# A change to a kernel

A Trainium2 kernel in raw Bass. Each change is traced through the code before it is run; then its result is given, and at the end why.

## The inputs

From the reference program:

~~~python
kernel_name = 'mk_adaln_d1_jaxref_r8_c929d4'
~~~

The reference program's inputs, by name, type and shape:

~~~text
L0_attn_x: float32 [16, 256, 128]
L0_attn_ln1_w: float32 [128]
L0_attn_Wq: float32 [128, 128]
L0_attn_Wk: float32 [128, 128]
L0_attn_Wv: float32 [128, 128]
L0_attn_rel_bias: float32 [32, 16]
L0_attn_scale: float32 [16]
L0_attn_Wo: float32 [128, 128]
L0_attn_ln2_w: float32 [128]
L0_attn_W1: float32 [128, 512]
L0_attn_W2: float32 [512, 128]
L0_ffn_gate_w: float32 [32, 128]
L0_ffn_w1: float32 [32, 128, 96]
L0_ffn_w3: float32 [32, 128, 96]
L0_ffn_w2: float32 [32, 96, 128]
L0_ffn_e_bias: float32 [32]
L0_c: float32 [16, 128]
L0_wmod: float32 [128, 768]
~~~

## The kernel

This version passes the check below. Parts that the changes do not touch are left out, as marked.

~~~python
from contextlib import ExitStack
import numpy as np
import concourse.bass as bass
from concourse import mybir
ALU = mybir.AluOpType
ACT = mybir.ActivationFunctionType
F32 = mybir.dt.float32
BF16 = mybir.dt.bfloat16
I32 = mybir.dt.int32
U32 = mybir.dt.uint32
AX_X = mybir.AxisListType.X
RMAX = bass.bass_isa.ReduceOp.max
P = 128
NB, SEQ, D = 16, 256, 128
TPB = SEQ // P
NT = NB * TPB
H, HD = 16, 8
HID = 512
NBUCKET, MAXDIST = 32, 128
NE, TOPK, INNER = 32, 4, 96
LN_EPS, RMS_EPS, KQ_EPS = 1e-5, 1e-6, 1e-6
MASKED = -1e30
SAFE = 80.0
RL = 3 * P
UNITS = H // 2
HW = SEQ + P
UW = 2 * HW
SLOT = 64
REGION = NB * SEQ + P
DUMMY = NE * REGION
# ... lines 31 to 36 stand in the diff
    out = np.zeros((NBUCKET, RL), np.float32)
    exact = NBUCKET // 2
    for d in range(1, SEQ):
# ... lines 40 to 46 left out
def build(nc, x, ln1_w, Wq, Wk, Wv, rel_bias, scale, Wo, ln2_w, W1, W2, gate_w, w1, w3, w2, e_bias, c, wmod,
          onehot, out):
    ctx = ExitStack()
    with ctx:
        def sb(name, shape, dt=F32):
            return ctx.enter_context(nc.sbuf_tensor(name, shape, dt))
        def sem(name):
# ... lines 54 to 61 left out
        ident = sb("ident", [P, P])
        identb = sb("identb", [P, P], BF16)
        tri = sb("tri", [P, P], BF16)
        onesb = sb("onesb", [P, P], BF16)
# ... lines 66 to 70 left out
        w1s = sb("w1s", [P, HID])
        w2s = sb("w2s", [P, HID // P, D])
# ... lines 73 to 75 left out
        gateT = sb("gateT", [P, NE])
# ... lines 77 to 87 left out
        modb = sb("modb", [P, NB, 4, D])
        X = sb("X", [P, NT, D])
        Y = sb("Y", [P, NT, D])
# ... lines 91 to 93 left out
        stats = sb("stats", [P, NT, 6])
        mean = sb("mean", [P, NT])
        var = sb("var", [P, NT])
        rstd = sb("rstd", [P, NT])
        st1 = sb("st1", [P, NT])
        st2 = sb("st2", [P, NT])
        XH = sb("XH", [P, TPB, D])
# ... lines 101 to 109 left out
        NARG = 2 * TPB * H + TPB
        arg = sb("arg", [P, NARG])
        rs = sb("rs", [P, NARG])
        nt1 = sb("nt1", [P, NARG])
        nt2 = sb("nt2", [P, NARG])
        em = sb("em", [P, TPB])
        L = [sb(f"L{i}", [P, UW]) for i in range(2)]
        LM = sb("LM", [P, UW])
        PR = [sb(f"PR{i}", [P, UW]) for i in range(4)]
        YT = sb("YT", [P, H // 4, SEQ])
        rden = sb("rden", [P, TPB, H])
        YN = sb("YN", [P, TPB, D])
        YNT = sb("YNT", [P, SEQ])
        mT = [YT[:, 2 * i, :] for i in range(2)]
        YS = [YT[:, 2 * i + 1, :].rearrange("p (t d) -> p t d", t=TPB) for i in range(2)]
        hid = [sb(f"hid{i}", [P, HID // P, SEQ]) for i in range(2)]
        zt = XH
        hid_flat = [hid[i][:, :, :].rearrange("p c t -> p (c t)") for i in range(2)]
        mrow = hid_flat[1][0:NB, 0:4 * D].rearrange("b (m d) -> b m d", m=4)
# ... lines 129 to 136 stand in the diff
        top = sb("top", [P, TPB, 8])
        topi = sb("topi", [P, TPB, 8], U32)
        OH = sb("OH", [P, TPB, TOPK, NE])
        OHT = sb("OHT", [P, TPB, TOPK, NE])
        maskb = sb("maskb", [P, TPB, NE], BF16)
        seen = sb("seen", [P, NE], BF16)
# ... lines 143 to 149 stand in the diff
        cnt = sb("cnt", [P, NE])
        cnti = sb("cnti", [P, NE], I32)
        ntile = sb("ntile", [P, NE])
# ... lines 153 to 156 left out
        ge2 = sb("ge2", [P, 2, NE])
        tv = sb("tv", [P, 4])
        treg = sb("treg", [1, 4, P], I32)
# ... lines 160 to 166 stand in the diff
        aa = [QKN[:, 0:XG * INNER], QKR[:, 0:XG * INNER]]
        aT = [hid[1][:, 0:2, :].rearrange("p a b -> p (a b)"), YT[:, 2:4, :].rearrange("p a b -> p (a b)")]
        yo = [hid[1][:, 2:4, :].rearrange("p a b -> p (a b)"), YT[:, 0:2, :].rearrange("p a b -> p (a b)")]
        gidx = [sb(f"gidx{i}", [P, TOPK], I32) for i in range(2)]
        G = [SLOTS[:, i, :, :].rearrange("p a b -> p (a b)").bitcast(F32)[:, 0:TOPK * D]
             .rearrange("p (k d) -> p k d", k=TOPK) for i in range(2)]
        acc = [sb(f"acc{i}", [P, D]) for i in range(2)]
        PS = ctx.enter_context(nc.psum_tensor("PS", [P, 8, 512], F32))
        names = """ld_c ld_x ld_w ld_b ld_e pool_c pool_s pool_n credit
            sc_act sc_dve sc_pe md_pe md_dve wr_mod ld_mod gt_pe gt_dve dr_pe dr_dve wr_dist rep_dist ld_bias bias0
            dve_s ln_ready flag_ready x_stats
            xh_ready xt_done hT_ready qkv_done sq_done ss_ready rs_done v_ready qn_done parts slots_ready qkt_done
# ... lines 179 to 185 stand in the diff
        s = {n: sem(n) for n in names}
        block = ctx.enter_context(nc.Block())
        def bank(b, n=512, m=0):
            return PS[:, b, m:m + n]
        def settle(eng):
            eng.sem_inc(s["settled"], 1)
        class Steps:
            def __init__(self, eng, name, start=0, alone=False):
                self.eng, self.sem, self.n, self.at, self.alone = eng, s[name], start, 0, alone
            def __call__(self, ins):
                ins.then_inc(self.sem, 1)
                self.n += 1
                return ins
            def wait(self):
                self.eng.wait_ge(self.sem, self.at + self.n)
                if self.alone:
                    settle(self.eng)
        def rsqrt(eng, step, y, a, t1, t2, fused=True):
            step(eng.tensor_scalar(y.bitcast(I32), a.bitcast(I32), -0.5, float(0x5f3759df), ALU.mult, ALU.add))
            for _ in range(3):
                step.wait()
                step(eng.tensor_tensor(t1, y, y, ALU.mult))
                step.wait()
                if fused:
                    step(eng.scalar_tensor_tensor(t2, t1, -0.5, a, ALU.mult, ALU.mult))
                    step.wait()
                    last = step(eng.scalar_tensor_tensor(y, t2, 1.5, y, ALU.add, ALU.mult))
                else:
                    step(eng.tensor_tensor(t2, t1, a, ALU.mult))
                    step.wait()
                    step(eng.tensor_scalar(t1, t2, -0.5, 1.5, ALU.mult, ALU.add))
# ... lines 217 to 240 stand in the diff
            return tok(buf, b, t).rearrange("p a d -> p (a d)")
        @block.sync
        def _(sp):
            for dst, src in ((csb[:, :], c), ):
                sp.dma_start(dst, src).then_inc(s["ld_c"], 16)
            sp.dma_start(modb[:, 0:2, :, :].rearrange("p a b d -> p (a b d)")[:, 0:6 * D], wmod).then_inc(s["ld_c"], 16)
            sp.dma_start(relb[:, :], rel_bias).then_inc(s["ld_b"], 16)
            sp.dma_start(oneh[:, :], onehot).then_inc(s["ld_b"], 16)
            sp.dma_start(scol[:, :], scale.rearrange("(h a) -> h a", a=1)).then_inc(s["ld_b"], 16)
            sp.dma_start(srow[:, :], scale.rearrange("(a h) -> a h", a=1).to_broadcast([P, H])).then_inc(s["ld_b"], 16)
            xv = x.rearrange("b (t p) d -> p (b t) d", p=P)
            for i in range(4):
                sp.dma_start(X[:, i * 8:(i + 1) * 8, :], xv[:, i * 8:(i + 1) * 8, :]).then_inc(s["ld_x"], 16)
            for dst, src in ((wqkv[:, 0:D], Wq), (wqkv[:, D:2 * D], Wk), (wqkv[:, 2 * D:], Wv), (wo[:, :], Wo),
                             (w1s[:, :], W1), (w2s[:, :, :], W2.rearrange("(c p) d -> p c d", p=P)),
                             (ln1[:, :], ln1_w.rearrange("(p a) -> p a", a=1)),
                             (ln2[:, :], ln2_w.rearrange("(p a) -> p a", a=1)), (gate[:, :], gate_w),
                             (ebias[:, :], e_bias.rearrange("(a e) -> a e", a=1).to_broadcast([P, NE])),
                             (w2e[:, :, :], w2.rearrange("e i d -> i e d"))):
                sp.dma_start(dst, src).then_inc(s["ld_w"], 16)
# ... lines 261 to 263 left out
            sp.dma_start(dist_rep, dist_row.rearrange("h (a l) -> h a l", a=1).to_broadcast([H, P, RL])).then_inc(s["rep_dist"], 16)
            sp.wait_ge(s["rep_dist"], 16)
            for h in range(H):
                for n, w in ((0, SEQ), (1, P)):
                    src = bass.AP(dist_rep.tensor, h * P * RL + P - 1, [[RL - 1, P], [1, w]])
                    at = (h % 2) * HW + (SEQ if n else 0)
                    sp.dma_start(BIAS[:, h // 2, at:at + w], src).then_inc(s["ld_bias"], 16)
# ... lines 271 to 281 left out
            sp.dma_start(xs[DUMMY:DUMMY + P, :], zeros).then_inc(s["zero_done"], 16)
            sp.wait_ge(s["rows_ready"], 1)
            with sp.Fori(0, NE) as e:
                row = sp.value_load(rowi[0:1, bass.ds(e, 1)], min_val=0, max_val=DUMMY - P)
                sp.dma_start(xs[bass.ds(row, P), :], zeros).then_inc(s["zero_done"], 16)
            sp.wait_ge(s["zero_done"], 16 * (NE + 1))
            sp.wait_ge(s["scat0"], 16 * NT * TOPK // 2)
            sp.wait_ge(s["scat1"], 16 * NT * TOPK // 2)
            sp.wait_ge(s["t_ready"], 1)
            rows_of = treg[0:1, 2:4, :].rearrange("p a b -> p (a b)")
            def load_pair(i, buf):
                rows = load_many(mybir.EngineType.SP, rows_of, i * XG, DUMMY)
                for j in range(2 * XG):
                    sp.dma_start(xg[buf + j // XG][:, (j % XG) * P:(j % XG + 1) * P],
                                 xs[bass.ds(rows[j], P), :]).then_inc(s[f"x_rows{buf + j // XG}"], 16)
# ... lines 297 to 312 left out
            for par in range(2):
                sp.wait_ge(s[f"ost{par}"], 16 + 16 * NT // 2)
        @block.gpsimd
        def _(pool):
# ... lines 317 to 342 left out
            pool.sem_inc(s["hr_ready"], 2)
# ... lines 344 to 368 left out
            def row_max(b, units):
                with pool.If(big == 1):
                    for u in units:
                        pool.wait_ge(s["g_in"], b * UNITS + u + 1)
                        settle(pool)
                        pool.partition_all_reduce(LM[:, :], L[u % 2][:, :], P, RMAX).then_inc(s["g_max"], 1)
# ... lines 375 to 383 left out
            sequence(0, 0)
            with pool.Fori(0, (NB - 2) // 2) as two:
                b = two * 2 + 1
# ... lines 387 to 403 stand in the diff
                    pool.wait_ge(s["y_ev"], i + par + 1 + 2)
                    settle(pool)
                    pool.dma_start(ys[bass.ds((i + par) * XG * P, XG * P), :].rearrange("(j p) d -> p j d", p=P),
                                   yo[par].rearrange("p (j d) -> p j d", j=XG)).then_inc(s["yst"], 16)
                    pool.wait_ge(s["yst"], 16 * (i + par) + 16)
                    pool.sem_inc(s["y_free"], 1)
            pool.wait_ge(s["pos_all"], 1)
            with pool.Fori(0, NT // 2) as two:
                n = two * 2
                for par in range(2):
                    pool.wait_ge(s["g_free"], n + par + 1)
                    settle(pool)
                    pool.tensor_copy(gidx[par][:, :], POS[:, bass.ds((n + par) * TOPK, TOPK)]).then_inc(s["pool_g"], 1)
                    pool.wait_ge(s["pool_g"], n + par + 1)
                    settle(pool)
                    for k in range(TOPK):
                        pool.indirect_dma_start(out=G[par][:, k, :], out_offset=None, in_=ys,
                                                in_offset=bass.IndirectOffsetOnAxis(ap=gidx[par][:, k:k + 1], axis=0)
                                                ).then_inc(s[f"gsem{par}"], 16)
        @block.scalar
        def _(act):
            act.sem_inc(s["qkt_act"], 2)
            act.sem_inc(s["exp_done"], 2)
            act.sem_inc(s["ynt_ready"], 1)
            act.sem_inc(s["y_ready"], 1)
            act.wait_ge(s["ld_c"], 32)
            act.activation(cth[:, :], csb[:, :], ACT.Tanh, scale=0.5).then_inc(s["sc_act"], 1)
            def make_hT(b, par):
# ... lines 432 to 435 left out
                act.activation(hsq[:, :], bank(CTX, SEQ, SEQ), ACT.Square, bias=c0, scale=a).then_inc(s["hT_ready"], 1)
# ... lines 437 to 448 left out
            def qk_half(b, par, qk):
                act.wait_ge(s["qkt_done"], b * 4 + 2 * qk + 1)
                act.activation(QKT[par][:, qk, :, 0:P], bank(PRE).bitcast(BF16).rearrange("p (u t) -> p u t", u=UNITS),
                               ACT.Copy).then_inc(s["qkt_act"], 1)
            def exp(b, u):
# ... lines 454 to 456 left out
                act.activation(PR[u % 4][:, :], L[u % 2][:, :], ACT.Exp).then_inc(s["exp_done"], 1)
            def context(b, half):
                act.wait_ge(s["pv_done"], b * 4 + 2 * half + 2 + 2)
                act.activation(YT[:, 2 * half:2 * half + 2, :].rearrange("p g t -> p (g t)"), bank(CTX + half),
                               ACT.Copy).then_inc(s["yt_ready"], 1)
            def yn_T(b):
                act.wait_ge(s["o4_done"], b + 1)
                act.activation(YNT[:, :], bank(CTX, SEQ), ACT.Copy).then_inc(s["ynt_ready"], 1)
            def y_out(b):
                act.wait_ge(s["o5_done"], b + 1 + 2)
                act.activation(tok(Y, b, 0, TPB), bank(CTX + 1, SEQ).rearrange("p (t d) -> p t d", t=TPB),
                               ACT.Copy).then_inc(s["y_ready"], 1)
# ... lines 469 to 501 left out
            sequence(0, 0, first=True)
            with act.Fori(0, (NB - 4) // 2) as two:
                b = two * 2 + 1
                sequence(b, 1)
                sequence(b + 1, 0)
            sequence(NB - 3, 1)
            sequence(NB - 2, 0, last_two=True)
# ... lines 509 to 531 stand in the diff
                act.activation(sg[par].rearrange("p (a b i) -> p a b i", a=2, b=2),
                               PS[:, 2 + 2 * par:4 + 2 * par, 0:4 * INNER]
                               .rearrange("p a (b g i) -> p a b g i", b=2, g=2)[:, :, :, 0, :],
                               ACT.Silu).then_inc(s["sg_act"], 1)
            def a_T(i, par):
                act.wait_ge(s["at_pe"], i + 1)
                act.wait_ge(s["y_pe"], i + 1)
                act.activation(aT[par][0:INNER, :], PS[0:INNER, 2 + 2 * par, :], ACT.Copy).then_inc(s["at_act"], 1)
            act.sem_inc(s["at_act"], 2)
            with act.Fori(0, XSTEPS // 2) as two:
                i = two * 2
# ... lines 543 to 547 left out
        def _(pe):
            pe.sem_inc(s["pv_done"], 2)
            pe.sem_inc(s["o5_done"], 2)
            pe.sem_inc(s["xt_done"], 1)
            pe.wait_ge(s["pool_c"], 1)
            pe.wait_ge(s["sc_dve"], 1)
            pe.transpose(bank(0, NB), cth[:, :], ident[0:NB, 0:NB]).then_inc(s["sc_pe"], 1)
# ... lines 555 to 558 left out
            pe.matmul(PS[0:NB, 2, :], scT[:, :], wm[:, 2 * D:6 * D], start=True, stop=True).then_inc(s["md_pe"], 1)
# ... lines 560 to 562 left out
            pe.transpose(bank(4, NE), gate[:, :], ident[0:NE, 0:NE]).then_inc(s["gt_pe"], 1)
# ... lines 564 to 592 left out
            def scores(b, par, u):
# ... lines 594 to 597 left out
                at = S_A if u % 2 == 0 else S_B
# ... lines 599 to 669 left out
            x_T(0, first=True)
# ... lines 671 to 675 left out
            sequence(0, 0, first=True)
            with pe.Fori(0, (NB - 4) // 2) as two:
                b = two * 2 + 1
# ... lines 679 to 681 left out
            sequence(NB - 2, 0, last_two=True)
            sequence(NB - 1, 1, last=True, last_two=True)
            ctx_T(NB - 1)
# ... lines 685 to 731 stand in the diff
            for j in range(4):
                last = pe.matmul(PS[0:1, 1, j * P:(j + 1) * P], tv[:, j:j + 1], ident[:, :], start=True, stop=True)
            last.then_inc(s["tv_pe"], 1)
# ... lines 735 to 738 left out
            def rows_T(i, buf, turn):
                pe.wait_ge(s[f"x_rows{buf}"], 16 * XG * (turn + 1))
                pe.wait_ge(s["xt_ev"], i + 1)
                for j in range(XG):
                    last = pe.transpose(bank(buf % 2, P, j * P), xg[buf][:, j * P:(j + 1) * P], ident[:, :])
                last.then_inc(s["xt_pe"], 1)
            def gate_up(i, par, experts):
# ... lines 746 to 748 left out
                settle(pe)
# ... lines 750 to 760 left out
            def down(i, par, experts):
# ... lines 762 to 764 left out
                for j, e in enumerate(experts):
                    last = pe.matmul(bank(6 + par, P, j * P), aT[par][0:INNER, j * P:(j + 1) * P], w2f[:, bass.ds(e * D, D)],
                                     start=True, stop=True)
                last.then_inc(s["y_pe"], 1)
            pe.sem_inc(s["y_pe"], 2)
            rows_T(0, 0, 0)
            rows_T(1, 1, 0)
            with pe.Fori(0, XSTEPS // 4) as four:
# ... lines 773 to 781 left out
                        down(i + par, par, ex[par * XG:(par + 1) * XG])
        @block.vector
        def _(dve):
# ... lines 785 to 791 stand in the diff
            dve.sem_inc(s["y_free"], 2)
            dve.sem_inc(s["g_free"], 2)
            for n in range(2):
                dve.sem_inc(s[f"ost{n}"], 16)
# ... lines 796 to 830 left out
            dve.tensor_copy(gateT[:, :], bank(4, NE)).then_inc(s["gt_dve"], 1)
# ... lines 832 to 851 left out
            dve.sem_inc(s["x_stats"], 1)
# ... lines 853 to 881 left out
            def split(b):
# ... lines 883 to 890 left out
                dve.tensor_tensor(qr[0], qn[0], slot(0, 0)[:, :, 0, :], ALU.subtract).then_inc(s["parts"], 1)
                dve.wait_ge(s["parts"], b * 6 + 2)
                dve.tensor_tensor(qr[1], qn[1], slot(1, 1)[:, :, 0, :], ALU.subtract).then_inc(s["parts"], 1)
# ... lines 894 to 907 left out
            def add(b, u):
# ... lines 909 to 911 left out
                at = S_A if u % 2 == 0 else S_B
# ... lines 913 to 915 left out
                with dve.If(big == 1):
# ... lines 917 to 920 left out
                    dve.tensor_tensor(m[:, :, P:SEQ], m[:, :, P:SEQ], m[:, :, SEQ:], ALU.max).then_inc(s["g_dve"], 1)
                    dve.wait_ge(s["g_dve"], b * UNITS + u + 1)
                    dve.tensor_tensor(v[:, :, 0:SEQ], v[:, :, 0:SEQ], m[:, :, 0:SEQ], ALU.subtract)
                    dve.tensor_tensor(v[:, :, SEQ:], v[:, :, SEQ:], m[:, :, P:SEQ], ALU.subtract).then_inc(s["l_ready"], 1)
                with dve.Else():
                    plus_bias().then_inc(s["l_ready"], 1)
            def normalize(b):
# ... lines 928 to 931 left out
                dve.tensor_tensor(YN[:, :, :].rearrange("p t (h d) -> p t h d", d=HD), v[:, :, :, 0:HD],
                                  rden[:, :, :].unsqueeze(3).to_broadcast([P, TPB, H, HD]), ALU.mult).then_inc(s["o3_done"], 1)
# ... lines 934 to 960 left out
            sequence(0, 0, first=True)
            with dve.Fori(0, (NB - 4) // 2) as two:
                b = two * 2 + 1
# ... lines 964 to 970 left out
            row_stats(dve, st, Y)
            mean_var(dve, st)
            st.wait()
            st(dve.tensor_tensor(st1[:, :], mean[:, :], mean[:, :], ALU.mult))
            st.wait()
            st(dve.scalar_tensor_tensor(var[:, :], st1[:, :], RMS_EPS, var[:, :], ALU.add, ALU.add))
            st.wait()
# ... lines 978 to 1032 stand in the diff
                step(dve.tensor_tensor(sel[:, :, :], score[:, :, :], ebias[:, :].unsqueeze(1).to_broadcast([P, TPB, NE]), ALU.add))
                step.wait()
                settle(dve)
# ... lines 1036 to 1038 left out
                step.wait()
                settle(dve)
                for t in range(TPB):
# ... lines 1042 to 1052 stand in the diff
                dve.tensor_reduce(maskb[:, :, :], OH[:, :, :, :].rearrange("p t k e -> p t e k"), AX_X, ALU.max
                                  ).then_inc(s["r_mask"], 1)
                dve.tensor_scalar(IDX[:, bass.ds(b * TPB * TOPK, TPB * TOPK)], ids, 0.0, None, ALU.add)
                step(dve.tensor_tensor(OHT[:, :, :, :], OH[:, :, :, :],
                                       score[:, :, :].unsqueeze(2).to_broadcast([P, TPB, TOPK, NE]), ALU.mult))
                step.wait()
                step(dve.tensor_reduce(rk[:, :], oht, AX_X, ALU.add))
                step.wait()
                step(dve.tensor_reduce(wsum[:, :], rk[:, :].rearrange("p (t k) -> p t k", t=TPB), AX_X, ALU.add))
                step.wait()
                step(dve.reciprocal(wsum[:, :], wsum[:, :]))
                step.wait()
# ... lines 1065 to 1089 stand in the diff
            dve.scalar_tensor_tensor(rowi[:, :], iota_e[0:1, :], float(REGION), cnt[0:1, :], ALU.mult, ALU.add
                                     ).then_inc(s["rows_ready"], 1)
            st(dve.tensor_scalar(cnti[:, :], cnt[:, :], float(P - 1), None, ALU.add))
# ... lines 1093 to 1099 left out
            st(dve.tensor_tensor(tstart[:, :], tend[:, :], ntile[:, :], ALU.subtract))
# ... lines 1101 to 1104 left out
            st(dve.tensor_tensor(ge2[:, :, :], ge[:, :, :], ntile[:, :].unsqueeze(1).to_broadcast([P, 2, NE]), ALU.mult))
            st(dve.tensor_reduce(tv[:, 0:2], ge[:, :, :], AX_X, ALU.add))
# ... lines 1107 to 1116 left out
            dve.tensor_scalar(tv[:, 0:2], tv[:, 0:2], float(NE - 1), None, ALU.min).then_inc(s["tv_ready"], 1)
# ... lines 1118 to 1155 left out
            with dve.Fori(0, NT // 2) as two:
                n2 = two * 2
                for par in range(2):
                    n = n2 + par
                    dve.wait_ge(s[f"gsem{par}"], n2 * (TOPK * 8) + 16 * TOPK)
# ... lines 1161 to 1168 left out
                    dve.sem_inc(s["g_free"], 1)
# ... lines 1170 to 1196 left out
~~~

## The check

Each version is built for the chip and then run in the instruction-level simulator with its race detector on. The run must end, and the outputs must be finite and agree with the reference within bounds. A version can fail by a data race, a semaphore race, a deadlock, NaN or inf, wrong values, a read of memory that it has not written, or a refusal by the build. The simulator fills memory that was never written with NaN and refuses most reads of bytes that still belong to an earlier tile.

## Change 1, to the kernel above

~~~diff
--- before.py
+++ after.py
@@ -31,6 +31,7 @@
 XTILES = NT * TOPK + NE
 XG = 4
 XSTEPS = XTILES // XG
+GROUP = 4
 S_A, S_B = 0, 2
 PRE, CTX = 4, 6
 def bucket_one_hot():
@@ -129,8 +130,8 @@
         mtmp = hid_flat[1][0:NB, 4 * D:6 * D].rearrange("b (m d) -> b m d", m=2)
         oneh = hid_flat[0][0:NBUCKET, 0:RL]
         drow = hid_flat[0][0:H, RL:2 * RL]
-        H2 = [hid[i][:, 0, :].rearrange("p (t d) -> p t d", t=TPB) for i in range(2)]
-        H2T = [hid[i][:, 1, :] for i in range(2)]
+        H2 = [PR[i][:, 0:SEQ].rearrange("p (t d) -> p t d", t=TPB) for i in range(GROUP)]
+        H2T = [PR[i][:, SEQ:2 * SEQ] for i in range(2)]
         th = sb("th", [P, TPB, NE])
         score = sb("score", [P, TPB, NE])
         sel = sb("sel", [P, TPB, NE])
@@ -143,7 +144,11 @@
         rank = sb("rank", [P, TPB, NE])
         rk = sb("rk", [P, TPB * TOPK])
         wsum = sb("wsum", [P, TPB])
-        posi = [sb(f"posi{i}", [P, TPB * TOPK], I32) for i in range(2)]
+        posi = [sb(f"posi{i}", [P, TPB * TOPK], I32) for i in range(GROUP)]
+        mean_g = sb("mean_g", [P, GROUP * TPB])
+        rstd_g = sb("rstd_g", [P, GROUP * TPB])
+        var_g = sb("var_g", [P, GROUP * TPB])
+        tg = [sb(f"tg{i}", [P, GROUP * TPB]) for i in range(3)]
         IDX = sb("IDX", [P, NT * TOPK])
         RK = sb("RK", [P, NT * TOPK])
         WT = sb("WT", [P, NT * TOPK])
@@ -160,7 +165,7 @@
         rowi = sb("rowi", [1, NE], I32)
         POS = sb("POS", [P, NT * TOPK], I32)
         BIG = V[0][:, :, :, :].rearrange("p t h s -> p (t h s)")
-        zeros = hid[0][:, 2, 0:P]
+        zeros = L[0][:, 0:P]
         xg = [PR[i][:, 0:XG * P] for i in range(4)]
         xgT = [V[1][:, i, :, :].rearrange("p h s -> p (h s)") for i in range(2)]
         sg = [L[i][:, 0:XG * INNER] for i in range(2)]
@@ -179,7 +184,7 @@
             qkt_act qkt_dve qk_done l_ready g_max g_in g_dve exp_done pv_done yt_ready o2_done o3_done o4_done
             ynt_ready o5_done y_ready
             c_s ys_staged m_t m_tev m_hid relu_act relu_dve m_z z_done x_done
-            r_s h2_ready r_t r_tev r_lg r_th r_mask r_rank r_evac pos_ready
+            m_s rt_s rg_s h2_free h2_ready r_t r_tev r_lg r_th r_mask r_rank r_evac pos_ready
             d_s cnt_pe zero_ready zero_done x_meta x_rows0 x_rows1 x_rows2 x_rows3 sc_done tv_pe tv_ready rows_ready t_ready w_free
             xt_pe xt_ev gu_pe sg_act a_dve at_pe at_act y_pe y_ev yst y_free pos_all settled hr_ready
             idx_in gsem0 gsem1 acc_s acc_ready g_free ost0 ost1 e_s scat0 scat1 pool_g""".split()
@@ -217,24 +222,23 @@
                     step.wait()
                     last = step(eng.tensor_tensor(y, y, t1, ALU.mult))
             return last
-        def mean_var(dve, step):
+        def mean_var(dve, step, n=NT, mean=mean, var=var, tmp=rstd, st1=st1, st2=st2):
             step.wait()
-            step(dve.tensor_tensor(st1[:, :], stats[:, :, 1], stats[:, :, 4], ALU.add))
-            step(dve.tensor_tensor(st2[:, :], stats[:, :, 1], stats[:, :, 4], ALU.subtract))
-            step(dve.tensor_tensor(rstd[:, :], stats[:, :, 2], stats[:, :, 5], ALU.add))
+            step(dve.tensor_tensor(st1[:, 0:n], stats[:, 0:n, 1], stats[:, 0:n, 4], ALU.add))
+            step(dve.tensor_tensor(st2[:, 0:n], stats[:, 0:n, 1], stats[:, 0:n, 4], ALU.subtract))
+            step(dve.tensor_tensor(tmp[:, 0:n], stats[:, 0:n, 2], stats[:, 0:n, 5], ALU.add))
             step.wait()
-            step(dve.tensor_scalar(mean[:, :], st1[:, :], 0.5, None, ALU.mult))
-            step(dve.scalar_tensor_tensor(st2[:, :], st2[:, :], 0.25, st2[:, :], ALU.mult, ALU.mult))
+            step(dve.tensor_scalar(mean[:, 0:n], st1[:, 0:n], 0.5, None, ALU.mult))
+            step(dve.scalar_tensor_tensor(st2[:, 0:n], st2[:, 0:n], 0.25, st2[:, 0:n], ALU.mult, ALU.mult))
             step.wait()
-            step(dve.scalar_tensor_tensor(var[:, :], rstd[:, :], 1.0 / D, st2[:, :], ALU.mult, ALU.add))
+            step(dve.scalar_tensor_tensor(var[:, 0:n], tmp[:, 0:n], 1.0 / D, st2[:, 0:n], ALU.mult, ALU.add))
         def load_many(engine, table, at, top):
             return nc.values_load_multi_w_load_instructions(table[:, bass.ds(at, 8)], engines=[engine], min_val=0,
                                                             max_val=top)[1]
         def row_stats(dve, step, src):
-            with dve.Fori(0, NT) as n:
-                dve.bn_stats(stats[:, bass.ds(n, 1), :].rearrange("p a s -> p (a s)"),
-                             src[:, bass.ds(n, 1), :].rearrange("p a d -> p (a d)")).then_inc(step.sem, 1)
-            step.n += NT
+            for n in range(NT):
+                last = dve.bn_stats(stats[:, n, :], src[:, n, :])
+            step(last)
         def tok(buf, b, t=0, n=1):
             return buf[:, bass.ds(b * TPB + t, n), :]
         def tok1(buf, b, t):
@@ -387,17 +391,24 @@
                 sequence(b, 1)
                 sequence(b + 1, 0)
             sequence(NB - 1, 1, last=True)
-            with pool.Fori(0, NB // 2) as two:
-                b = two * 2
-                for par in range(2):
-                    pool.wait_ge(s["pos_ready"], b + par + 1)
+            def scatter(g, first=False):
+                for j in range(GROUP):
+                    b = g * GROUP + j
+                    pool.wait_ge(s["pos_ready"], b + 1)
                     settle(pool)
                     for t in range(TPB):
                         for k in range(TOPK):
                             pool.indirect_dma_start(
                                 out=xs, out_offset=bass.IndirectOffsetOnAxis(
-                                    ap=posi[par][:, t * TOPK + k:t * TOPK + k + 1], axis=0),
-                                in_=H2[par][:, t, :], in_offset=None).then_inc(s[f"scat{par}"], 16)
+                                    ap=posi[j][:, t * TOPK + k:t * TOPK + k + 1], axis=0),
+                                in_=H2[j][:, t, :], in_offset=None).then_inc(s[f"scat{j % 2}"], 16)
+                    if not first or j > 0:
+                        pool.wait_ge(s[f"scat{(j + 1) % 2}"], (g * GROUP + j + 1) // 2 * (TPB * TOPK * 16))
+                        pool.sem_inc(s["h2_free"], 1)
+            pool.sem_inc(s["h2_free"], GROUP)
+            scatter(0, first=True)
+            with pool.Fori(1, NB // GROUP) as g:
+                scatter(g)
             with pool.Fori(0, XSTEPS // 2) as two:
                 i = two * 2
                 for par in range(2):
@@ -509,23 +520,27 @@
             sequence(NB - 1, 1, last=True, last_two=True)
             yn_T(NB - 1)
             y_out(NB - 1)
-            with act.Fori(0, NB // 2) as two:
-                b = two * 2
-                for par in range(2):
-                    act.wait_ge(s["m_t"], b + par + 1)
-                    act.activation(mT[par], bank(par, SEQ), ACT.Copy).then_inc(s["m_tev"], 1)
-                for par in range(2):
-                    act.wait_ge(s["m_hid"], b + par + 1)
-                    act.activation(hid[par][:, 0:2, :].rearrange("p c t -> p (c t)"), bank(2 + 2 * par),
-                                   ACT.Relu).then_inc(s["relu_act"], 1)
-            with act.Fori(0, NB // 2) as two:
-                b = two * 2
-                for par in range(2):
-                    act.wait_ge(s["r_t"], b + par + 1)
-                    act.activation(H2T[par], bank(4 * par, SEQ), ACT.Copy).then_inc(s["r_tev"], 1)
-                    act.wait_ge(s["r_lg"], b + par + 1)
-                    act.activation(th[:, :, :].rearrange("p t e -> p (t e)"), bank(4 * par + 1, TPB * NE),
-                                   ACT.Tanh, scale=0.5).then_inc(s["r_th"], 1)
+            def group(g, mlp=True, route=True):
+                for j in range(GROUP):
+                    m, r, par = g * GROUP + j, (g - 1) * GROUP + j, j % 2
+                    if mlp:
+                        act.wait_ge(s["m_t"], m + 1)
+                        act.activation(mT[par], bank(0, SEQ), ACT.Copy).then_inc(s["m_tev"], 1)
+                    if route:
+                        act.wait_ge(s["r_t"], r + 1)
+                        act.activation(H2T[par], bank(4, SEQ), ACT.Copy).then_inc(s["r_tev"], 1)
+                    if mlp:
+                        act.wait_ge(s["m_hid"], m + 1)
+                        act.activation(hid[par][:, 0:2, :].rearrange("p c t -> p (c t)"), bank(1),
+                                       ACT.Relu).then_inc(s["relu_act"], 1)
+                    if route:
+                        act.wait_ge(s["r_lg"], r + 1)
+                        act.activation(th[:, :, :].rearrange("p t e -> p (t e)"), bank(5, TPB * NE),
+                                       ACT.Tanh, scale=0.5).then_inc(s["r_th"], 1)
+            group(0, route=False)
+            with act.Fori(1, NB // GROUP) as g:
+                group(g)
+            group(NB // GROUP, mlp=False)
             def silu(i, par):
                 act.wait_ge(s["gu_pe"], i + 1)
                 act.wait_ge(s["a_dve"], i + 1)
@@ -685,47 +700,51 @@
             yn_T(NB - 1)
             y_out(NB - 1, 1)
             pe.wait_ge(s["y_ready"], NB + 1)
-            with pe.Fori(0, NB // 2) as two:
-                b = two * 2
-                for par in range(2):
-                    pe.wait_ge(s["ys_staged"], b + par + 1)
-                    for t in range(TPB):
-                        last = pe.transpose(bank(par, P, t * P), YS[par][:, t, :], ident[:, :])
-                    last.then_inc(s["m_t"], 1)
-                for par in range(2):
-                    pe.wait_ge(s["m_tev"], b + par + 1)
-                    for ch in range(HID // P):
-                        last = pe.matmul(bank(2 + 2 * par + ch // 2, SEQ, (ch % 2) * SEQ), w1s[:, ch * P:(ch + 1) * P],
-                                         mT[par], start=True, stop=True)
-                    last.then_inc(s["m_hid"], 1)
-                for par in range(2):
-                    pe.wait_ge(s["relu_act"], b + par + 1)
-                    pe.wait_ge(s["relu_dve"], b + par + 1)
-                    pe.wait_ge(s["z_done"], b + par + 1)
-                    for t in range(TPB):
+            def group(g, mlp=True, route=True):
+                for j in range(GROUP):
+                    m, r, par = g * GROUP + j, (g - 1) * GROUP + j, j % 2
+                    if mlp:
+                        pe.wait_ge(s["ys_staged"], m + 1)
+                        for t in range(TPB):
+                            last = pe.transpose(bank(0, P, t * P), YS[par][:, t, :], ident[:, :])
+                        last.then_inc(s["m_t"], 1)
+                    if route:
+                        pe.wait_ge(s["h2_ready"], r + 1)
+                        for t in range(TPB):
+                            last = pe.transpose(bank(4, P, t * P), H2[j][:, t, :], ident[:, :])
+                        last.then_inc(s["r_t"], 1)
+                    if mlp:
+                        pe.wait_ge(s["m_tev"], m + 1)
                         for ch in range(HID // P):
-                            last = pe.matmul(bank(6 + par, P, t * P), hid[par][:, ch, t * P:(t + 1) * P], w2s[:, ch, :],
-                                             start=(ch == 0), stop=(ch == HID // P - 1))
-                    last.then_inc(s["m_z"], 1)
-            with pe.Fori(0, NB // 2) as two:
-                b = two * 2
-                for par in range(2):
-                    at = 4 * par
-                    pe.wait_ge(s["h2_ready"], b + par + 1)
-                    for t in range(TPB):
-                        last = pe.transpose(bank(at, P, t * P), H2[par][:, t, :], ident[:, :])
-                    last.then_inc(s["r_t"], 1)
-                    pe.wait_ge(s["r_tev"], b + par + 1)
-                    for t in range(TPB):
-                        last = pe.matmul(bank(at + 1, NE, t * NE), H2T[par][:, t * P:(t + 1) * P], gateT[:, :],
-                                         start=True, stop=True)
-                    last.then_inc(s["r_lg"], 1)
-                    pe.wait_ge(s["r_mask"], b + par + 1)
-                    pe.matmul(bank(at + 2, NE), tri[:, :], maskb[:, 0, :], start=True, stop=False)
-                    pe.matmul(bank(at + 2, NE), onesb[:, :], seen[:, :], start=False, stop=True)
-                    pe.matmul(bank(at + 2, NE, NE), tri[:, :], maskb[:, 1, :], start=True, stop=False)
-                    pe.matmul(bank(at + 2, NE, NE), onesb[:, :], maskb[:, 0, :], start=False, stop=False)
-                    pe.matmul(bank(at + 2, NE, NE), onesb[:, :], seen[:, :], start=False, stop=True).then_inc(s["r_rank"], 1)
+                            last = pe.matmul(bank(1 + ch // 2, SEQ, (ch % 2) * SEQ), w1s[:, ch * P:(ch + 1) * P],
+                                             mT[par], start=True, stop=True)
+                        last.then_inc(s["m_hid"], 1)
+                    if route:
+                        pe.wait_ge(s["r_tev"], r + 1)
+                        for t in range(TPB):
+                            last = pe.matmul(bank(5, NE, t * NE), H2T[par][:, t * P:(t + 1) * P], gateT[:, :],
+                                             start=True, stop=True)
+                        last.then_inc(s["r_lg"], 1)
+                    if mlp:
+                        pe.wait_ge(s["relu_act"], m + 1)
+                        pe.wait_ge(s["relu_dve"], m + 1)
+                        pe.wait_ge(s["z_done"], m + 1)
+                        for t in range(TPB):
+                            for ch in range(HID // P):
+                                last = pe.matmul(bank(3, P, t * P), hid[par][:, ch, t * P:(t + 1) * P], w2s[:, ch, :],
+                                                 start=(ch == 0), stop=(ch == HID // P - 1))
+                        last.then_inc(s["m_z"], 1)
+                    if route:
+                        pe.wait_ge(s["r_mask"], r + 1)
+                        pe.matmul(bank(6, NE), tri[:, :], maskb[:, 0, :], start=True, stop=False)
+                        pe.matmul(bank(6, NE), onesb[:, :], seen[:, :], start=False, stop=True)
+                        pe.matmul(bank(6, NE, NE), tri[:, :], maskb[:, 1, :], start=True, stop=False)
+                        pe.matmul(bank(6, NE, NE), onesb[:, :], maskb[:, 0, :], start=False, stop=False)
+                        pe.matmul(bank(6, NE, NE), onesb[:, :], seen[:, :], start=False, stop=True).then_inc(s["r_rank"], 1)
+            group(0, route=False)
+            with pe.Fori(1, NB // GROUP) as g:
+                group(g)
+            group(NB // GROUP, mlp=False)
             pe.wait_ge(s["pos_ready"], NB)
             pe.matmul(bank(0, NE), onesb[:, :], seen[:, :], start=True, stop=True).then_inc(s["cnt_pe"], 1)
             pe.wait_ge(s["tv_ready"], 1)
@@ -785,7 +804,7 @@
             st = Steps(dve, "dve_s")
             dve.sem_inc(s["qkt_dve"], 2)
             dve.sem_inc(s["l_ready"], 2)
-            dve.sem_inc(s["z_done"], 2)
+            dve.sem_inc(s["z_done"], 1)
             dve.sem_inc(s["xt_ev"], 2)
             dve.sem_inc(s["a_dve"], 2)
             dve.sem_inc(s["y_ev"], 2)
@@ -978,55 +997,62 @@
             rsqrt(dve, st, rstd[:, :], var[:, :], st1[:, :], st2[:, :])
             st.wait()
             dve.wait_ge(s["ld_mod"], 16)
-            base_m = st.n
-            with dve.Fori(0, NB // 2) as two:
-                b = two * 2
-                step = Steps(dve, "dve_s")
-                step.at = b * 2 + base_m
-                for par in range(2):
-                    dve.tensor_scalar(YS[par], tok(Y, b + par, 0, TPB), 0.0, None, ALU.add).then_inc(s["ys_staged"], 1)
-                for par in range(2):
-                    dve.wait_ge(s["m_hid"], b + par + 1)
-                    dve.tensor_scalar(hid[par][:, 2:4, :].rearrange("p c t -> p (c t)"), bank(3 + 2 * par), 0.0, None,
-                                      ALU.max).then_inc(s["relu_dve"], 1)
-                for par in range(2):
-                    dve.wait_ge(s["m_z"], b + par + 1)
-                    for t in range(TPB):
-                        last = dve.scalar_tensor_tensor(zt[:, t, :], bank(6 + par, P, t * P),
-                                                        rstd[:, bass.ds((b + par) * TPB + t, 1)], YS[par][:, t, :],
-                                                        ALU.mult, ALU.add)
-                    last.then_inc(s["z_done"], 1)
-                    dve.wait_ge(s["z_done"], b + par + 1 + 2)
-                    step(dve.tensor_tensor(zt[:, :, :], zt[:, :, :], modb[:, bass.ds(b + par, 1), 0, :].to_broadcast([P, TPB, D]),
-                                           ALU.mult))
-                    step.wait()
-                    step(dve.tensor_tensor(tok(X, b + par, 0, TPB), tok(X, b + par, 0, TPB), zt[:, :, :], ALU.add))
-                    step.wait()
-            st.n = base_m + 2 * NB
             dve.memset(zeros, 0.0).then_inc(s["zero_ready"], 1)
-            row_stats(dve, st, X)
-            mean_var(dve, st)
-            st.wait()
-            st(dve.tensor_scalar(var[:, :], var[:, :], LN_EPS, None, ALU.add))
-            st.wait()
-            rsqrt(dve, st, rstd[:, :], var[:, :], st1[:, :], st2[:, :])
-            st.wait()
-            base_r = st.n
-            STEPS_R = 12
-            def route(b, par, before=None):
-                step = Steps(dve, "dve_s")
-                step.at = b * STEPS_R + base_r
-                if before is not None:
-                    dve.wait_ge(s[f"scat{par}"], before * (TPB * TOPK * 16))
-                for t in range(TPB):
-                    last = dve.tensor_scalar(H2[par][:, t, :], tok1(X, b, t), mean[:, bass.ds(b * TPB + t, 1)],
-                                             rstd[:, bass.ds(b * TPB + t, 1)], ALU.subtract, ALU.mult)
+            STEPS_M, STEPS_R, STEPS_G = 4, 15, 17
+            def stage(b, par):
+                dve.tensor_scalar(YS[par], tok(Y, b, 0, TPB), 0.0, None, ALU.add).then_inc(s["ys_staged"], 1)
+            def relu(b, par):
+                dve.wait_ge(s["m_hid"], b + 1)
+                dve.tensor_scalar(hid[par][:, 2:4, :].rearrange("p c t -> p (c t)"), bank(2), 0.0, None,
+                                  ALU.max).then_inc(s["relu_dve"], 1)
+            def mlp_out(b, j):
+                step = Steps(dve, "m_s")
+                step.at = b * STEPS_M
+                dve.wait_ge(s["m_z"], b + 1)
+                for t in range(TPB):
+                    last = dve.scalar_tensor_tensor(zt[:, t, :], bank(3, P, t * P), rstd[:, bass.ds(b * TPB + t, 1)],
+                                                    YS[j % 2][:, t, :], ALU.mult, ALU.add)
+                last.then_inc(s["z_done"], 1)
+                dve.wait_ge(s["z_done"], b + 1 + 1)
+                step(dve.tensor_tensor(zt[:, :, :], zt[:, :, :], modb[:, bass.ds(b, 1), 0, :].to_broadcast([P, TPB, D]),
+                                       ALU.mult))
+                step.wait()
+                step(dve.tensor_tensor(tok(X, b, 0, TPB), tok(X, b, 0, TPB), zt[:, :, :], ALU.add))
+                step.wait()
+                settle(dve)
+                for t in range(TPB):
+                    step(dve.bn_stats(stats[:, j * TPB + t, :], tok1(X, b, t)))
+                step.wait()
+                assert step.n == STEPS_M, step.n
+            def group_stats(g):
+                step = Steps(dve, "rg_s")
+                step.at = g * STEPS_G
+                mean_var(dve, step, GROUP * TPB, mean_g, var_g, tg[0], tg[1], tg[2])
+                step.wait()
+                step(dve.tensor_scalar(var_g[:, :], var_g[:, :], LN_EPS, None, ALU.add))
+                step.wait()
+                rsqrt(dve, step, rstd_g[:, :], var_g[:, :], tg[1][:, :], tg[2][:, :])
+                step.wait()
+                assert step.n == STEPS_G, step.n
+            def modulated(b, j):
+                step = Steps(dve, "rt_s")
+                step.at = b * STEPS_R
+                dve.wait_ge(s["h2_free"], b + 1)
+                for t in range(TPB):
+                    c_ = j * TPB + t
+                    last = dve.tensor_scalar(H2[j][:, t, :], tok1(X, b, t), mean_g[:, c_:c_ + 1], rstd_g[:, c_:c_ + 1],
+                                             ALU.subtract, ALU.mult)
                 step(last)
                 step.wait()
-                step(dve.tensor_tensor(H2[par], H2[par], modb[:, bass.ds(b, 1), 2, :].to_broadcast([P, TPB, D]), ALU.mult))
-                step.wait()
-                dve.tensor_tensor(H2[par], H2[par], modb[:, bass.ds(b, 1), 1, :].to_broadcast([P, TPB, D]),
+                step(dve.tensor_tensor(H2[j], H2[j], modb[:, bass.ds(b, 1), 2, :].to_broadcast([P, TPB, D]), ALU.mult))
+                step.wait()
+                dve.tensor_tensor(H2[j], H2[j], modb[:, bass.ds(b, 1), 1, :].to_broadcast([P, TPB, D]),
                                   ALU.add).then_inc(s["h2_ready"], 1)
+            ids = nt1[:, 0:TPB * TOPK]
+            oht = OHT[:, :, :, :].rearrange("p t k e -> p (t k) e")
+            def pick(b):
+                step = Steps(dve, "rt_s", start=2)
+                step.at = b * STEPS_R
                 dve.wait_ge(s["r_th"], b + 1)
                 step(dve.tensor_scalar(score[:, :, :], th[:, :, :], 0.5, 0.5, ALU.mult, ALU.add))
                 step.wait()
@@ -1042,11 +1068,9 @@
                     last = dve.max_index(topi[:, t, :], top[:, t, :], sel[:, t, :])
                 step(last)
                 step.wait()
-                ids = nt1[:, 0:TPB * TOPK]
                 step(dve.tensor_copy(ids.rearrange("p (t k) -> p t k", t=TPB), topi[:, :, 0:TOPK]))
                 step.wait()
                 oh = OH[:, :, :, :].rearrange("p t k e -> p (t k) e")
-                oht = OHT[:, :, :, :].rearrange("p t k e -> p (t k) e")
                 step(dve.tensor_tensor(oh, iota_e[:, :].unsqueeze(1).to_broadcast([P, TPB * TOPK, NE]),
                                        ids.unsqueeze(2).to_broadcast([P, TPB * TOPK, NE]), ALU.is_equal))
                 step.wait()
@@ -1065,25 +1089,44 @@
                 dve.tensor_tensor(WT[:, bass.ds(b * TPB * TOPK, TPB * TOPK)].rearrange("p (t k) -> p t k", t=TPB),
                                   rk[:, :].rearrange("p (t k) -> p t k", t=TPB),
                                   wsum[:, :].unsqueeze(2).to_broadcast([P, TPB, TOPK]), ALU.mult)
+                assert step.n == STEPS_R - 3, step.n
+            def place(b, j):
+                step = Steps(dve, "rt_s", start=STEPS_R - 3)
+                step.at = b * STEPS_R
                 dve.wait_ge(s["r_rank"], b + 1)
-                dve.tensor_tensor(OHT[:, :, :, :], OH[:, :, :, :],
-                                  bank(4 * par + 2, TPB * NE).rearrange("p (t e) -> p t e", t=TPB).unsqueeze(2)
-                                  .to_broadcast([P, TPB, TOPK, NE]), ALU.mult).then_inc(s["r_s"], 1)
-                dve.tensor_tensor(seen[:, :], seen[:, :], maskb[:, 0, :], ALU.add).then_inc(s["r_s"], 1)
-                dve.wait_ge(s["r_s"], b * 3 + 2)
+                step(dve.tensor_tensor(OHT[:, :, :, :], OH[:, :, :, :],
+                                       bank(6, TPB * NE).rearrange("p (t e) -> p t e", t=TPB).unsqueeze(2)
+                                       .to_broadcast([P, TPB, TOPK, NE]), ALU.mult))
+                step(dve.tensor_tensor(seen[:, :], seen[:, :], maskb[:, 0, :], ALU.add))
+                step.wait()
                 dve.tensor_tensor(seen[:, :], seen[:, :], maskb[:, 1, :], ALU.add)
-                dve.tensor_reduce(rk[:, :], oht, AX_X, ALU.add).then_inc(s["r_s"], 1)
-                dve.wait_ge(s["r_s"], b * 3 + 3)
+                step(dve.tensor_reduce(rk[:, :], oht, AX_X, ALU.add))
+                step.wait()
                 dve.tensor_scalar(RK[:, bass.ds(b * TPB * TOPK, TPB * TOPK)], rk[:, :], 0.0, None, ALU.add)
-                dve.scalar_tensor_tensor(posi[par][:, :], ids, float(REGION), rk[:, :], ALU.mult, ALU.add
+                dve.scalar_tensor_tensor(posi[j][:, :], ids, float(REGION), rk[:, :], ALU.mult, ALU.add
                                          ).then_inc(s["pos_ready"], 1)
                 assert step.n == STEPS_R, step.n
-            for par in range(2):
-                route(par, par)
-            with dve.Fori(1, NB // 2) as two:
-                for par in range(2):
-                    route(two * 2 + par, par, before=two)
-            st.n = base_r + NB * STEPS_R
+            def group(g, mlp=True, route=True):
+                for j in range(GROUP):
+                    m, r = g * GROUP + j, (g - 1) * GROUP + j
+                    if mlp:
+                        stage(m, j % 2)
+                    if route:
+                        modulated(r, j)
+                    if mlp:
+                        relu(m, j % 2)
+                    if route:
+                        pick(r)
+                    if mlp:
+                        mlp_out(m, j)
+                    if route:
+                        place(r, j)
+                if mlp:
+                    group_stats(g)
+            group(0, route=False)
+            with dve.Fori(1, NB // GROUP) as g:
+                group(g)
+            group(NB // GROUP, mlp=False)
             dve.wait_ge(s["cnt_pe"], 1)
             st(dve.tensor_copy(cnt[:, :], bank(0, NE)))
             st.wait()
~~~

### Trace

1. The diff, in order.
- `GROUP = 4` is added.
- `H2` becomes four views `PR[i][:, 0:256]`, and `H2T` becomes `PR[0..1][:, 256:512]`.
- `posi` grows to 4. `mean_g`, `rstd_g`, `var_g` and `tg` are new, each [128, 8] fp32.
- `zeros` moves to `L[0][:, 0:128]`.
- `m_s rt_s rg_s h2_free` replace `r_s`.
- `mean_var` gains parameters, and `row_stats` is unrolled with one increment.
- Pool: `scatter(g)` with `h2_free`.
- ACT, PE and DVE: the MLP of group g is interleaved with routing of group g-1. MLP uses banks 0 to 3, routing banks 4 to 6.
- The `z_done` seed becomes 1, and the full-tensor statistics of X are removed.

2. `row_stats`. Only the bn_stats for n = 31 increments, so `step.n` rises by 1. `mean_var` opens with `step.wait()`, which waits on that last instruction. VectorE is a strict FIFO queue, but the Trainium skill's VectorE page warns that its drain does not make a same-engine read-after-write safe. Here a semaphore wait on the last of 32 stands before the read, and the earlier 31 were issued ahead of it in that queue. The callers' `st.n` follows the new count by itself.

3. Step counts. `m_s`: mult, add, two bn_stats, so 4 = `STEPS_M`. `rg_s`: `mean_var` 3+2+1 = 6, LN_EPS 7, then `rsqrt` 1 + 3×3 = 10, so 17 = `STEPS_G`. `rt_s`: `modulated` 2. `pick` does score, sel, max, index, ids, one-hot, product, rk, wsum and reciprocal, which is 10 and reaches 12 (part of this span is left out, but the old total was 12). `place` adds 3, giving 15. The bases `b*4`, `b*15`, `g*17` hold, since on each counter the helpers for b end before those for b+1 begin. Dropping the old `st.n = ...` lines is right, because nothing in the groups increments `dve_s`.

4. Can the engines lock each other? One middle trip, m = 5, r = 1.
- DVE: stage, modulated (`h2_free` ≥ 2), relu (waits `m_hid` ≥ 6), pick (`r_th` ≥ 2), mlp_out (`m_z` ≥ 6), place (`r_rank` ≥ 2).
- PE: `ys_staged`, `h2_ready`, `m_tev`, `r_tev`, then relu and `z_done`, then `r_mask`.
- ACT: `m_t`, `r_t`, `m_hid`, `r_lg`.

Each wait is for something already issued earlier on the other queue: `r_mask` comes from pick, before mlp_out, and `relu_dve` comes before pick. Group 0 has only MLP and the final `group(4, mlp=False)` only r = 12..15. No cycle appears.

5. `z_done`. Seed 1. PE at m = 0 waits 1; DVE then raises it to 2 and waits `b + 1 + 1` = 2. PE at m = 1 waits 2, meaning bank 3 of m = 0 is read. At m = 15 PE waits 16 and DVE reaches 17. The single bank 3 is covered by the lowered seed.

6. Single banks, one writer ahead of one reader.
- Bank 0: rewritten for m+1 after PE passed `m_tev` ≥ m+1.
- Bank 1 and bank 2: after `relu_act` and `relu_dve`.
- Bank 4: after `r_tev`.
- Bank 5: ACT's Tanh read ends before `r_th`, which DVE awaits before `r_mask`, which PE awaits.
- Bank 6: place(r) reads it and passes `step.wait()` before pick(r+1) raises `r_mask`.

ACT and DVE read different banks (1 and 2), so no collision arises there. The rank groups in bank 6 start with `start=True` at column 0, finish, then start again at column 32: the first is closed, so clearing bits does it no harm. Afterwards `bank(0, NE)` for the count waits `pos_ready` ≥ 16.

7. Reuse of `YS`, `mT`, `hid` by parity. stage(m) rewrites `YS[m%2]` after mlp_out(m-2) passed `z_done`, and its transpose preceded `m_z`. ACT's relu into `hid[par]` for m needs `m_hid`(m), whose chain goes back to `ys_staged`(m), issued after DVE waited `m_z`(m-1). That orders it after the matmuls of m-2. `mT[par]` closes by the same chain through `m_t`.

8. `H2` in PR. Could attention still read PR? The PV matmuls precede Y, and DVE's statistics read Y; the exact `y_ready` wait is among left-out lines, but PE's printed `y_ready` ≥ NB + 1 precedes its first transpose, and modulated(0) comes after DVE consumed those results. The H2 columns 0:256 and H2T columns 256:512 do not meet. `xg` takes 0:512 of all four, and SP waits both `scat` totals: 16·32·4/2 = 1024, against 8 batches × 8 × 16 = 1024. The H2T reads ended before `r_lg`, which feeds the counts behind `t_ready`.

9. `h2_free`. Seed 4. Scatter of batch k ≥ 1 releases batch k-1. modulated(4) waits 5: the release after batch 1's issue, which needs `pos_ready` ≥ 2, long past. modulated(15) waits 16: release of batch 11, made at batch 12, and place(12) comes before. `posi[j]` is rewritten later than modulated of that batch, so it is covered too.

10. Which DMA completions does each release await? j = 0, g = 1: `scat1` ≥ (5//2)·128 = 256, both odd batches 1 and 3. j = 1, g = 0: `scat0` ≥ 128, batch 0. j = 2: `scat1` ≥ 128, batch 1. j = 3: `scat0` ≥ 256, batches 0 and 2. Last, g = 3, j = 3: `scat0` ≥ 1024. Could later increments fill the count early, a hazard the Trainium skill's DMA page describes for DMAs sharing a semaphore? The next batch of that parity is issued only after the wait, and each wait asks for the full count of everything issued on it. The floor division on loop variable g in a wait value is a new expression form; the printed lines do not show whether the builder lowers it.

11. `zeros` in `L[0]`. The memset comes before the MLP, after Y is complete, so the exponentials reading L are over. Nothing in the groups writes L; `sg` uses it only after SP has passed `zero_done` and loaded rows. The old place in `hid[0]` would have been overwritten by relu, and the move avoids that.

12. DVE scratch across the interleave. `ids` in `nt1`, `OH` and `maskb` live from pick to place. mlp_out between them touches `zt`, X and `stats`; group_stats uses `tg`. `stats` 0:8 of group g is rewritten only after group_stats(g-1) waited. `mean_g` is rewritten at the end of a group, after its four `modulated` calls. Global `rstd` keeps Y's value, since X now uses `rstd_g`. The `seen` updates wait `r_rank`, so PE has read the old value.

13. Space: two `posi` and six small tiles add about 256 bytes of payload per partition, while no large tile is added. Operands stay on DVE, ACT and PE.

14. No fault was found. The riskiest new access is the rewrite of `H2[j]` while scatter DMAs of four batches earlier may read it; `dve.wait_ge(s["h2_free"], b + 1)` with pool's full-count `scat` wait closes it. The residual doubt is the floor division in a runtime wait value, and left-out lines. The forecast is a pass.

Verdict before the run: it passes the check (chance of passing: 82 in 100).

### Result

The version passed the check.

## Why change 1 passed

A near version failed with a data race:

~~~text
RaceCondition: Single-core race (core 0)
READ(tg2) without proper synchronization with prior op WRITE(tg2) which is DVE instruction #730, but this READ is only synchronized with DVE instructions through #729.
Prior Instruction I-5978 : DVE TensorScalarPtr out=[dt.float32@tg2_set:[[8, 128], [1, 8]]] in=[dt.float32@tg2_set:[[8, 128], [1, 8]], 0.25, dt.float32@tg2_set:[[8, 128], [1, 8]]] op0=AluOpType.mult reverse0=False op1=AluOpType.mult reverse1=False apply_transpose=False is_tensor_scalar_addr=False is_scalar_tensor_tensor=True is_tensor_tensor_scan=False negate_second_output=False  update:S[rg_s]++1
[cut]
~~~

From that version to this one:

~~~diff
--- before.py
+++ after.py
@@ -999,5 +999,5 @@
             dve.wait_ge(s["ld_mod"], 16)
             dve.memset(zeros, 0.0).then_inc(s["zero_ready"], 1)
-            STEPS_M, STEPS_R, STEPS_G = 4, 15, 16
+            STEPS_M, STEPS_R, STEPS_G = 4, 15, 17
             def stage(b, par):
                 dve.tensor_scalar(YS[par], tok(Y, b, 0, TPB), 0.0, None, ALU.add).then_inc(s["ys_staged"], 1)
@@ -1034,5 +1034,5 @@
                 rsqrt(dve, step, rstd_g[:, :], var_g[:, :], tg[1][:, :], tg[2][:, :])
                 step.wait()
-                assert step.n == STEPS_G + 1, step.n
+                assert step.n == STEPS_G, step.n
             def modulated(b, j):
                 step = Steps(dve, "rt_s")
~~~

The place that could most easily have broken is the counter base in `group_stats`: `step.at = g * STEPS_G`, with every wait asking for `self.at + self.n`. This is right only if `STEPS_G` equals the increments that one group makes on `rg_s`. `mean_var` makes 3 + 2 + 1 = 6, the `LN_EPS` add makes 7, and `rsqrt` makes 1 + 3 × 3 = 10 more: 17. `STEPS_M, STEPS_R, STEPS_G = 4, 15, 17` and `assert step.n == STEPS_G, step.n` agree with that.

The near version had 16 and `assert step.n == STEPS_G + 1`, so its assert accepted the mismatch. For g = 0 the base is 0 either way. At g = 1 the semaphore already stands at 17 but the base is 16. The wait after the fifth step asks for 21, while that step raises `rg_s` to 22. The fifth step is the in-place square `scalar_tensor_tensor(st2, ..., 0.25, ...)` on `tg[2]`. The sixth, which forms `var`, reads `tg[2]`.

The message fits: a `WRITE(tg2)` with 0.25, mult and mult, `update:S[rg_s]++1`, is #730, and the read is synchronized only through #729. The group is not printed; g = 1 is likely. The rule, that queue order alone does not make a read after a write safe, comes from the message and from the Trainium skill's VectorE page.

The trace in hindsight. The forecast was right. Step 3 decided it: 6, then 7, then 10 more gives 17 = `STEPS_G`, the very count that the near version had wrong. 

Step 14 ranks the `H2[j]` rewrite as riskiest; its closing line holds on recount (`modulated(15)` needs 16 = 4 + 12 releases), but the tested weak spot was `STEPS_G`. The pass settles the open doubt of steps 10 and 14, floor division on the loop variable in a wait value: it builds and runs. Step 3's count for `pick` rested partly on left-out lines, yet the printed assert fixes it at 12. Step 8 rested on left-out lines for the attention handover. Behaviour on a chip is not run.

To carry over. When a change gives a helper its own semaphore with a per-trip base, count every increment of one trip and compare the total with the multiplier in the base. Test the second trip, since the first has base zero, and check that the assert compares with that same constant.
